# A change to a kernel

A Trainium2 kernel in Tile. Each change is traced through the code before it is run; then its result is given, and at the end why.

## The inputs

From the reference program:

~~~python
kernel_name = 'mk_seq_postln_d1_jaxref_r2_810fc7'
_drawn_inputs = setup_inputs
def setup_inputs(seed: int=0):
    np.random.seed(seed)
    _w = jnp.asarray
    def _L0_attn_setup():
        import jax, jax.numpy as jnp
        import numpy as np
        NUM_HEADS = 16
        key = jax.random.key(seed)
        kx, kq, kk, kv = jax.random.split(key, 4)
        N, S, D = (2, 2048, 512)
        scale = 1.0 / np.sqrt(D)
        x = jax.random.normal(kx, (N, S, D), dtype=jnp.float32)
        Wq = jax.random.normal(kq, (D, D), dtype=jnp.float32) * scale
        Wk = jax.random.normal(kk, (D, D), dtype=jnp.float32) * scale
        Wv = jax.random.normal(kv, (D, D), dtype=jnp.float32) * scale
        return {'x': x, 'Wq': Wq, 'Wk': Wk, 'Wv': Wv}
    _L0_attn_in = _L0_attn_setup()
    def _L0_ffn_setup():
        import jax, jax.numpy as jnp
        import numpy as np
        MAX_VAL = 100.0
        key = jax.random.key(seed)
        k1, k2, k3 = jax.random.split(key, 3)
        B, S, D_IN, D_OUT = (4, 4096, 512, 512)
        x = jax.random.normal(k1, (B, S, D_IN), dtype=jnp.float32)
        weights = jax.random.normal(k2, (D_OUT, D_IN), dtype=jnp.float32)
        scale = jnp.ones((D_OUT,), dtype=jnp.float32)
        bias = jax.random.normal(k3, (D_OUT,), dtype=jnp.float32)
        return {'x': x, 'weights': weights, 'scale': scale, 'bias': bias}
    _L0_ffn_in = _L0_ffn_setup()
    _d = {'L0_attn_x': _L0_attn_in['x'], 'L0_attn_Wq': _L0_attn_in['Wq'], 'L0_attn_Wk': _L0_attn_in['Wk'], 'L0_attn_Wv': _L0_attn_in['Wv'], 'L0_ffn_weights': _L0_ffn_in['weights'], 'L0_ffn_scale': _L0_ffn_in['scale'], 'L0_ffn_bias': _L0_ffn_in['bias']}
    _x0 = _d['L0_attn_x']
    _d['L0_attn_x'] = jax.random.normal(jax.random.fold_in(jax.random.key(seed), 1), (4, 2048, 512), dtype=_x0.dtype)
    del _x0
    return _d
def setup_inputs(seed=0):
    import zlib
    import numpy as np
    out = dict(_drawn_inputs(seed))
    spreads = {'L0_ffn_scale': (1.0, 0.2)}
    factors = {}
    for name, (base, spread) in spreads.items():
        noise = np.random.default_rng([zlib.crc32(name.encode()), seed]).standard_normal(out[name].shape)
        drawn = base * np.exp(spread * noise) if base else spread * noise
        out[name] = jnp.asarray(drawn.astype(out[name].dtype))
    for name, factor in factors.items():
        out[name] = (out[name] * factor).astype(out[name].dtype)
    return out
~~~

## The kernel

This version passes the check below.

~~~python
import math
from collections import defaultdict
from contextlib import ExitStack
import concourse.bass as bass
import concourse.tile as tile
from concourse import mybir
from concourse.bass import ds, ts
from concourse.masks import make_identity
from concourse._compat import with_exitstack
F32 = mybir.dt.float32
BF16 = mybir.dt.bfloat16
AF = mybir.ActivationFunctionType
ALU = mybir.AluOpType
AX = mybir.AxisListType
PSUM = bass.MemoryType.PSUM
@with_exitstack
def kernel_body(
    ctx: ExitStack,
    tc: tile.TileContext,
    x: bass.AP,
    wq: bass.AP,
    wk: bass.AP,
    wv: bass.AP,
    w_ffn: bass.AP,
    ffn_scale: bass.AP,
    ffn_bias: bass.AP,
    out: bass.AP,
):
    nc = tc.nc
    B, S, D = x.shape
    P = 128
    H = 16
    HD = D // H
    HG = 4
    NG = H // HG
    DC = D // P
    QB = 512
    NQB = S // QB
    NTQ = QB // P
    NT = S // P
    NKB = S // QB
    EPS = 1e-5
    MAX_VAL = 100.0
    SM_SCALE = 1.0 / math.sqrt(HD)
    STEPS = NQB * NT
    LEAD = NT + 2
    ctx.enter_context(tc.manual_schedule())
    const = ctx.enter_context(tc.tile_pool(name="const", bufs=1))
    xpool = ctx.enter_context(tc.tile_pool(name="xpool", bufs=NQB))
    stage = ctx.enter_context(tc.tile_pool(name="stage", bufs=4))
    xtpool = ctx.enter_context(tc.tile_pool(name="xtpool", bufs=NQB))
    kpool = ctx.enter_context(tc.tile_pool(name="kpool", bufs=2))
    qpool = ctx.enter_context(tc.tile_pool(name="qpool", bufs=3))
    vpool = ctx.enter_context(tc.tile_pool(name="vpool", bufs=2))
    ppool = ctx.enter_context(tc.tile_pool(name="ppool", bufs=3))
    apool = ctx.enter_context(tc.tile_pool(name="apool", bufs=2))
    work = ctx.enter_context(tc.tile_pool(name="work", bufs=2))
    once = ctx.enter_context(tc.tile_pool(name="once", bufs=1))
    small = ctx.enter_context(tc.tile_pool(name="small", bufs=2))
    psum = ctx.enter_context(tc.tile_pool(name="psum", bufs=1, space=PSUM))
    ps = psum.tile([P, 8, QB], F32, name="ps")
    SINGLE, SUMS = 6, 7
    free = list(range(7))
    def pairs(s):
        return [2 * ((s + i) % 3) for i in range(3)]
    def begin_step(s):
        X, Y, Z = pairs(s)
        free[:] = [Z, Z + 1, SINGLE, X, X + 1, Y, Y + 1]
    def bank(cols=QB):
        i = free.pop(0)
        free.append(i)
        return ps[:, i, :cols]
    def bank3(a, b):
        return bank(a * b).rearrange("p (a b) -> p a b", a=a)
    ident = const.tile([P, P], F32, name="ident")
    make_identity(nc, ident)
    ident_bf = const.tile([P, P], BF16, name="ident_bf")
    nc.vector.tensor_copy(ident_bf, ident)
    ones_bf = const.tile([P, P], BF16, name="ones_bf")
    nc.vector.memset(ones_bf, 1.0)
    ones = const.tile([P, HD], F32, name="ones")
    nc.vector.memset(ones, 1.0)
    power = const.tile([P, NTQ], F32, name="power")
    nc.vector.memset(power, -0.5)
    split = [const.tile([P, NTQ, HG, HD], BF16, name=f"split{i}") for i in range(2)]
    for t in split:
        nc.gpsimd.memset(t, 0.0)
    def load_weight(w, name):
        raw = xpool.tile([P, DC, D], F32, tag="xg", name=f"raw_{name}")
        nc.scalar.dma_start(out=raw, in_=w.rearrange("(c p) i -> p c i", p=P))
        return raw
    def transpose_weight(raw, name):
        wt = const.tile([P, DC, D], F32, name=f"{name}T")
        for ic in range(DC):
            pt = bank3(DC, P)
            for oc in range(DC):
                nc.tensor.transpose(pt[:, oc, :], raw[:, oc, ts(ic, P)], ident)
            nc.scalar.copy(wt[:, ic, :].rearrange("p (c o) -> p c o", c=DC), pt)
        return wt
    raws = {n: load_weight(w, n) for n, w in (("wk", wk), ("wq", wq), ("wv", wv), ("ws", w_ffn))}
    scale_t = const.tile([P, DC], F32, name="scale_t")
    nc.sync.dma_start(out=scale_t, in_=ffn_scale.rearrange("(c p) -> p c", p=P))
    bias_bc = const.tile([P, D], F32, name="bias_bc")
    nc.sync.dma_start(out=bias_bc, in_=ffn_bias.partition_broadcast(P))
    wkT = transpose_weight(raws["wk"], "wk")
    wqT = transpose_weight(raws["wq"], "wq")
    wvT = transpose_weight(raws["wv"], "wv")
    ws = raws["ws"]
    nc.vector.tensor_scalar(ws, ws, 0.0, 2.0, ALU.is_ge, ALU.mult)
    for oc in range(DC):
        nc.vector.tensor_scalar(
            ws[:, oc, :], ws[:, oc, :], 1.0, scale_t[:, oc : oc + 1], ALU.subtract, ALU.mult
        )
    wsT = transpose_weight(ws, "ws")
    xT = {}
    xg = {}
    kT = {}
    qT = {}
    vv = {}
    negm = {}
    parts = {}
    acc = {}
    outs = {}
    def transpose_x(b, g, j):
        if j == 0:
            xT[b, g] = xtpool.tile([P, DC, QB], F32, tag="xT", name=f"xT_{b}_{g}")
        xs = stage.tile([P, D], F32, tag="xs", name="xs")
        nc.sync.dma_start(out=xs, in_=x[b, ds(g * QB + j * P, P), :])
        pt = bank3(DC, P)
        for c in range(DC):
            nc.tensor.transpose(pt[:, c, :], xs[:, ts(c, P)], ident)
        nc.scalar.copy(xT[b, g][:, :, ts(j, P)], pt)
    def load_x(b, g):
        xg[b, g] = xpool.tile([P, NTQ, D], F32, tag="xg", name=f"x_{b}_{g}")
        nc.sync.dma_start(
            out=xg[b, g], in_=x[b, ds(g * QB, QB), :].rearrange("(j p) d -> p j d", p=P)
        )
    def piece(lhs, rhs, dst):
        pp = bank(P)
        for c in range(DC):
            nc.tensor.matmul(
                pp, lhsT=lhs(c), rhs=rhs(c), start=(c == 0), stop=(c == DC - 1)
            )
        nc.scalar.copy(dst, pp)
    def tokens(n, t):
        return lambda c: xT[n // NG, t // NTQ][:, c, ts(t % NTQ, P)]
    def weights(wT, n):
        return lambda c: wT[:, c, ts(n % NG, P)]
    def project_k(n, t):
        if n not in kT:
            kT[n] = kpool.tile([P, S], F32, tag="kT", name="kT")
        piece(weights(wkT, n), tokens(n, t), kT[n][:, ts(t, P)])
    def project_q(n, t):
        qb, j = divmod(t, NTQ)
        if (n, qb) not in qT:
            qT[n, qb] = qpool.tile([P, QB], F32, tag="qT", name="qT")
        piece(weights(wqT, n), tokens(n, t), qT[n, qb][:, ts(j, P)])
    def project_v(n, t):
        if n not in vv:
            vv[n] = vpool.tile([P, NT, P], F32, tag="vv", name="vv")
        piece(tokens(n, t), weights(wvT, n), vv[n][:, t, :])
    def max_unit(s, n, qb, u):
        qc, kb = divmod(u, NKB)
        if u == 0:
            parts[n, qb] = small.tile([P, NTQ, HG, NKB], F32, tag="part", name="part")
        part = parts[n, qb]
        banks = free[:HG]
        for h in range(HG):
            rows = slice(h * HD, (h + 1) * HD)
            nc.tensor.matmul(
                ps[:, banks[h], :], lhsT=qT[n, qb][rows, ts(qc, P)], rhs=kT[n][rows, ts(kb, QB)],
                start=True, stop=True,
            )
        X, Y, Z = pairs(s)
        left = [i for i in (Y, Y + 1, Z, Z + 1, X, X + 1, SINGLE) if i in banks]
        while left:
            i = left.pop(0)
            h, k = banks.index(i), 1
            if left and i % 2 == 0 and left[0] == i + 1 and banks[h + 1 : h + 2] == [i + 1]:
                left.pop(0)
                k = 2
            nc.vector.tensor_reduce(
                part[:, qc, h : h + k, kb], ps[:, i : i + k, :], AX.X, ALU.max, negate=True
            )
    def max_parts(n, qb):
        part = parts.pop((n, qb))
        nm = ps[:, SINGLE, : NTQ * HG].rearrange("p (q h) -> p q h", h=HG)
        sp = split[qb % 2]
        nc.vector.tensor_reduce(nm, part, AX.X, ALU.min)
        for t in range(3):
            nc.vector.tensor_copy(sp[:, :, :, t], nm)
            if t < 2:
                nc.vector.tensor_tensor(nm, nm, sp[:, :, :, t], ALU.subtract)
    def max_rows(n, qb):
        sp = split[qb % 2]
        pt = bank(QB // 2).bitcast(BF16)
        for qc in range(NTQ):
            nc.tensor.transpose(
                pt[:, ts(qc, P)], sp[:, qc, :, :].rearrange("p h d -> p (h d)"), ident_bf
            )
        negm[n, qb] = small.tile([P, QB], BF16, tag="negm", name="negm")
        nc.vector.tensor_copy(negm[n, qb], pt)
    def scores(s, n, qb, kc):
        X, Y, Z = pairs(s)
        banks = [ps[:, i, :] for i in (X, X + 1, Y, Y + 1)]
        for h in range(HG):
            rows = slice(h * HD, (h + 1) * HD)
            nc.tensor.matmul(
                banks[h], lhsT=ones_bf[rows, :], rhs=negm[n, qb][rows, :],
                start=True, stop=False,
            )
        for h in range(HG):
            rows = slice(h * HD, (h + 1) * HD)
            nc.tensor.matmul(
                banks[h], lhsT=kT[n][rows, ts(kc, P)], rhs=qT[n, qb][rows, :],
                start=False, stop=True,
            )
        p = ppool.tile([P, HG, QB], F32, tag="p", name="p")
        for h, i in ((0, X), (2, Y)):
            nc.scalar.activation(p[:, h : h + 2, :], ps[:, i : i + 2, :], AF.Exp, scale=SM_SCALE)
        return p
    def weighted(n, qb, kc, p, before):
        po = ps[:, SUMS, :]
        for h in range(HG):
            cols = slice(h * HD, (h + 1) * HD)
            nc.tensor.matmul(
                po[cols, :], lhsT=vv[n][:, kc, cols], rhs=p[:, h, :],
                start=(kc == 0), stop=(kc == NT - 1),
            )
        if kc == 1:
            acc[n, qb] = apool.tile([P, HG, QB], F32, tag="acc", name="acc")
        if kc > 0:
            a = acc[n, qb]
            nc.gpsimd.tensor_tensor(a, before if kc == 1 else a, p, ALU.add)
        if kc == NT - 1:
            oT = once.tile([P, QB], F32, tag="oT", name="oT")
            nc.scalar.copy(oT, po)
            outs[n, qb] = oT
    def denominators(n, qb):
        a = acc.pop((n, qb))
        pd = bank()
        for h in range(HG):
            nc.tensor.matmul(
                pd[h * HD : (h + 1) * HD, :], lhsT=ones, rhs=a[:, h, :],
                start=True, stop=True,
            )
        nc.vector.reciprocal(pd, pd)
        o = once.tile([P, QB], F32, tag="o", name="o")
        nc.vector.tensor_tensor(o, outs.pop((n, qb)), pd, ALU.mult)
        outs[n, qb] = o
    def add_attention(n, qb):
        b, g = divmod(n, NG)
        o = outs.pop((n, qb))
        pt = bank3(NTQ, P)
        for t in range(NTQ):
            nc.tensor.transpose(pt[:, t, :], o[:, ts(t, P)], ident)
        cols = xg[b, qb][:, :, ts(g, P)]
        nc.vector.tensor_tensor(cols, cols, pt, ALU.add)
    class Finish:
        def __init__(self, b, g):
            self.b, self.g = b, g
            self.mv, self.rs, self.nb, self.nT = {}, {}, {}, {}
        def row(self, j):
            return xg[self.b, self.g][:, j, :]
        def stats(self, i, j):
            if j == 0:
                self.mv[i] = small.tile([P, NTQ, 2], F32, tag=f"mv{i}", name="mv")
            st = small.tile([P, 6], F32, tag="st", name="st")
            nc.vector.bn_stats(st, self.row(j))
            nc.vector.bn_aggr(self.mv[i][:, j, :], st)
        def rstd(self, i):
            ve = small.tile([P, NTQ], F32, tag="ve", name="ve")
            nc.vector.tensor_scalar(ve, self.mv[i][:, :, 1], EPS, None, ALU.add)
            self.rs[i] = small.tile([P, NTQ], F32, tag=f"rs{i}", name="rs")
            nc.gpsimd.tensor_tensor(self.rs[i], ve, power, ALU.pow)
        def shift(self, i):
            self.nb[i] = small.tile([P, NTQ], F32, tag=f"nb{i}", name="nb")
            nc.vector.scalar_tensor_tensor(
                self.nb[i], self.mv[i][:, :, 0], -1.0, self.rs[i], ALU.mult, ALU.mult
            )
        def norm(self, i, j):
            nc.scalar.activation(
                self.row(j), self.row(j), AF.Identity,
                bias=self.nb[i][:, j : j + 1], scale=self.rs[i][:, j : j + 1],
            )
        def turn(self, j):
            pt = bank3(DC, P)
            for c in range(DC):
                nc.tensor.transpose(pt[:, c, :], self.row(j)[:, ts(c, P)], ident)
            self.nT[j] = work.tile([P, DC, P], F32, tag="nT", name="nT")
            nc.scalar.copy(self.nT[j], pt)
        def ffn(self, j, half):
            cols = ts(half, D // 2)
            py = bank(D // 2)
            for c in range(DC):
                nc.tensor.matmul(
                    py, lhsT=self.nT[j][:, c, :], rhs=wsT[:, c, cols],
                    start=(c == 0), stop=(c == DC - 1),
                )
            nc.vector.tensor_tensor(py, py, bias_bc[:, cols], ALU.add)
            nc.vector.tensor_scalar(py, py, MAX_VAL, -MAX_VAL, ALU.min, ALU.max)
            dst = self.row(j)[:, cols]
            nc.vector.tensor_tensor(dst, dst, py, ALU.add)
        def store(self):
            nc.sync.dma_start(
                out=out[self.b, ds(self.g * QB, QB), :].rearrange("(j p) d -> p j d", p=P),
                in_=xg[self.b, self.g],
            )
    N = B * NG
    total = N * STEPS
    beside, behind = defaultdict(list), defaultdict(list)
    load = defaultdict(float)
    def at(step, f, *args, cost=0.0):
        (beside if cost else behind)[step].append(lambda: f(*args))
        load[step] += cost
    def between(first, last, f, *args, cost):
        step = min(range(first, last + 1), key=lambda s: (load[s], s))
        at(step, f, *args, cost=cost)
    for n in range(N):
        b, g = divmod(n, NG)
        s0 = n * STEPS
        for qb in range(NQB):
            first = s0 + NT * qb
            at(first - 3, max_parts, n, qb)
            at(first - 1, max_rows, n, qb, cost=0.3)
            last = first + NT - 1
            at(last + 3, denominators, n, qb, cost=1.0)
            at(last + 4, add_attention, n, qb, cost=0.6)
            if g == NG - 1:
                f = Finish(b, qb)
                for j in range(NTQ):
                    at(last + 5 + j, f.stats, 1, j)
                at(last + 8, f.rstd, 1)
                at(last + 10, f.shift, 1)
                for j in range(NTQ):
                    at(last + 10 + 3 * j, f.norm, 1, j)
                    at(last + 12 + 3 * j, f.turn, j, cost=0.5)
                    at(last + 13 + 3 * j, f.ffn, j, 0, cost=1.7)
                    at(last + 14 + 3 * j, f.ffn, j, 1, cost=1.7)
                    at(last + 14 + 3 * j, f.stats, 2, j)
                at(last + 24, f.rstd, 2)
                at(last + 26, f.shift, 2)
                for j in range(NTQ):
                    at(last + 26 + j, f.norm, 2, j)
                at(last + 29, f.store)
    for n in range(N):
        b, g = divmod(n, NG)
        s0 = n * STEPS
        ready = [s0 - STEPS + 1] * NQB
        if g == 0:
            for i in range(NQB):
                at(s0 + 16 * i - 2, load_x, b, i)
                start = s0 - STEPS + (2, 10, 20, 31)[i]
                for j in range(NTQ):
                    at(start + j, transpose_x, b, i, j, cost=0.5)
                ready[i] = start + NTQ + 1
        for t in range(NT):
            between(ready[t // NTQ], s0 - LEAD - 1, project_k, n, t, cost=1.0)
        for t in range(NT):
            qb, j = divmod(t, NTQ)
            last = s0 + NT * qb - LEAD + NTQ * j - 1
            if g == NG - 1:
                last = min(last, s0 + (0, 9, 19, 30)[qb])
            between(max(s0 + NT * (qb - 2), s0 - 40), last, project_q, n, t, cost=1.0)
        for t in range(NT):
            between(max(s0 - 40, ready[t // NTQ]), s0 - 1, project_v, n, t, cost=1.0)
    held = before = None
    lo, hi = min(beside), max(max(beside), max(behind))
    for s in range(lo, hi + 1):
        now = None
        begin_step(s)
        if 0 <= s < total:
            n, at_n = divmod(s, STEPS)
            qb, kc = divmod(at_n, NT)
            now = (n, qb, kc, scores(s, n, qb, kc))
        for f in beside[s]:
            f()
        if 0 <= s + LEAD < total:
            n, at_n = divmod(s + LEAD, STEPS)
            max_unit(s, n, *divmod(at_n, NT))
        if held is not None:
            weighted(*held, before)
            before = held[3]
        held = now
        for f in behind[s]:
            f()
_INS = [
    "L0_attn_x",
    "L0_attn_Wq",
    "L0_attn_Wk",
    "L0_attn_Wv",
    "L0_ffn_weights",
    "L0_ffn_scale",
    "L0_ffn_bias",
]
_OUTS = [((4, 2048, 512), "float32")]
def kernel(**inputs):
    import numpy as _np
    import concourse.bacc as _bacc
    import concourse.tile as _tile
    from concourse import mybir as _mybir
    from concourse.bass_utils import run_bass_kernel_spmd as _run
    nc = _bacc.Bacc("TRN2", target_bir_lowering=False, num_devices=1)
    arrays, args = {}, []
    for name in _INS:
        a = _np.ascontiguousarray(inputs[name])
        arrays[f"in_{name}_dram"] = a
        args.append(nc.dram_tensor(f"in_{name}_dram", a.shape, _mybir.dt.from_np(a.dtype), kind="ExternalInput").ap())
    for i, (shape, dtype) in enumerate(_OUTS):
        dt = _mybir.dt.from_np(_np.dtype(dtype))
        args.append(nc.dram_tensor(f"out_{i}_dram", shape, dt, kind="ExternalOutput").ap())
    with _tile.TileContext(nc) as tc:
        kernel_body(tc, *args)
    r = _run(nc, [arrays], core_ids=[0])
    got = tuple(r.results[0][f"out_{i}_dram"] for i in range(len(_OUTS)))
    return got[0]
~~~

## The check

Each version is built for the chip and then run in the instruction-level simulator with its race detector on. The run must end, and the outputs must be finite and agree with the reference within bounds. A version can fail by a data race, a semaphore race, a deadlock, NaN or inf, wrong values, a read of memory that it has not written, or a refusal by the build. The simulator fills memory that was never written with NaN and refuses most reads of bytes that still belong to an earlier tile. Tile gives a tile its slot at its first write; tiles of one tag take their slots in the order in which the code first writes them, while other ready work may be reordered; a deadlock over slots is found when the kernel is built.

## Change 1, to the kernel above

~~~diff
--- before.py
+++ after.py
@@ -43,11 +43,14 @@
     MAX_VAL = 100.0
     SM_SCALE = 1.0 / math.sqrt(HD)
     STEPS = NQB * NT
+    THIRDS = (0, 172, 344, D)
     LEAD = NT + 2
     ctx.enter_context(tc.manual_schedule())
     const = ctx.enter_context(tc.tile_pool(name="const", bufs=1))
-    xpool = ctx.enter_context(tc.tile_pool(name="xpool", bufs=NQB))
+    xpool = ctx.enter_context(tc.tile_pool(name="xpool", bufs=2))
     stage = ctx.enter_context(tc.tile_pool(name="stage", bufs=4))
+    cpool = ctx.enter_context(tc.tile_pool(name="cpool", bufs=2))
+    dram = ctx.enter_context(tc.tile_pool(name="dram", bufs=1, space=bass.MemoryType.DRAM))
     xtpool = ctx.enter_context(tc.tile_pool(name="xtpool", bufs=NQB))
     kpool = ctx.enter_context(tc.tile_pool(name="kpool", bufs=2))
     qpool = ctx.enter_context(tc.tile_pool(name="qpool", bufs=3))
@@ -60,18 +63,24 @@
     psum = ctx.enter_context(tc.tile_pool(name="psum", bufs=1, space=PSUM))
     ps = psum.tile([P, 8, QB], F32, name="ps")
     SINGLE, SUMS = 6, 7
-    free = list(range(7))
+    used = []
+    order = list(range(7))
     def pairs(s):
         return [2 * ((s + i) % 3) for i in range(3)]
     def begin_step(s):
         X, Y, Z = pairs(s)
-        free[:] = [Z, Z + 1, SINGLE, X, X + 1, Y, Y + 1]
+        used.clear()
+        order[:] = [Z, Z + 1, SINGLE] + ([] if 0 <= s < total else [X, X + 1, Y, Y + 1])
     def bank(cols=QB):
-        i = free.pop(0)
-        free.append(i)
+        i = order[len(used) % len(order)]
+        used.append(i)
         return ps[:, i, :cols]
     def bank3(a, b):
         return bank(a * b).rearrange("p (a b) -> p a b", a=a)
+    def max_banks(s):
+        X, Y, Z = pairs(s)
+        fresh = [i for i in (Z, Z + 1, SINGLE) if i not in used]
+        return (fresh + [X, X + 1] + [i for i in (Z, Z + 1, SINGLE) if i in used])[:HG]
     ident = const.tile([P, P], F32, name="ident")
     make_identity(nc, ident)
     ident_bf = const.tile([P, P], BF16, name="ident_bf")
@@ -86,7 +95,10 @@
     for t in split:
         nc.gpsimd.memset(t, 0.0)
     def load_weight(w, name):
-        raw = xpool.tile([P, DC, D], F32, tag="xg", name=f"raw_{name}")
+        if name == "ws":
+            raw = xpool.tile([P, DC, D], F32, tag="xg", name="raw_ws")
+        else:
+            raw = ppool.tile([P, DC, D], F32, tag="p", name=f"raw_{name}")
         nc.scalar.dma_start(out=raw, in_=w.rearrange("(c p) i -> p c i", p=P))
         return raw
     def transpose_weight(raw, name):
@@ -113,7 +125,10 @@
         )
     wsT = transpose_weight(ws, "ws")
     xT = {}
+    xin = {}
+    res = {}
     xg = {}
+    xc = {}
     kT = {}
     qT = {}
     vv = {}
@@ -121,20 +136,18 @@
     parts = {}
     acc = {}
     outs = {}
+    rec = {}
+    def load_x(b, g, j):
+        xin[b, g, j] = xs = stage.tile([P, D], F32, tag="xs", name="xs")
+        nc.sync.dma_start(out=xs, in_=x[b, ds(g * QB + j * P, P), :])
     def transpose_x(b, g, j):
         if j == 0:
             xT[b, g] = xtpool.tile([P, DC, QB], F32, tag="xT", name=f"xT_{b}_{g}")
-        xs = stage.tile([P, D], F32, tag="xs", name="xs")
-        nc.sync.dma_start(out=xs, in_=x[b, ds(g * QB + j * P, P), :])
+        xs = xin.pop((b, g, j))
         pt = bank3(DC, P)
         for c in range(DC):
             nc.tensor.transpose(pt[:, c, :], xs[:, ts(c, P)], ident)
-        nc.scalar.copy(xT[b, g][:, :, ts(j, P)], pt)
-    def load_x(b, g):
-        xg[b, g] = xpool.tile([P, NTQ, D], F32, tag="xg", name=f"x_{b}_{g}")
-        nc.sync.dma_start(
-            out=xg[b, g], in_=x[b, ds(g * QB, QB), :].rearrange("(j p) d -> p j d", p=P)
-        )
+        nc.vector.tensor_copy(xT[b, g][:, :, ts(j, P)], pt)
     def piece(lhs, rhs, dst):
         pp = bank(P)
         for c in range(DC):
@@ -164,7 +177,9 @@
         if u == 0:
             parts[n, qb] = small.tile([P, NTQ, HG, NKB], F32, tag="part", name="part")
         part = parts[n, qb]
-        banks = free[:HG]
+        banks = max_banks(s)
+        if n == qb == 0:
+            kb, qc = divmod(u, NTQ)
         for h in range(HG):
             rows = slice(h * HD, (h + 1) * HD)
             nc.tensor.matmul(
@@ -219,14 +234,14 @@
         for h, i in ((0, X), (2, Y)):
             nc.scalar.activation(p[:, h : h + 2, :], ps[:, i : i + 2, :], AF.Exp, scale=SM_SCALE)
         return p
-    def weighted(n, qb, kc, p, before):
-        po = ps[:, SUMS, :]
+    def weighted(n, qb, kc, p, some):
         for h in range(HG):
             cols = slice(h * HD, (h + 1) * HD)
             nc.tensor.matmul(
-                po[cols, :], lhsT=vv[n][:, kc, cols], rhs=p[:, h, :],
+                ps[cols, SUMS, some], lhsT=vv[n][:, kc, cols], rhs=p[:, h, some],
                 start=(kc == 0), stop=(kc == NT - 1),
             )
+    def add_up(n, qb, kc, p, before):
         if kc == 1:
             acc[n, qb] = apool.tile([P, HG, QB], F32, tag="acc", name="acc")
         if kc > 0:
@@ -234,7 +249,7 @@
             nc.gpsimd.tensor_tensor(a, before if kc == 1 else a, p, ALU.add)
         if kc == NT - 1:
             oT = once.tile([P, QB], F32, tag="oT", name="oT")
-            nc.scalar.copy(oT, po)
+            nc.scalar.copy(oT, ps[:, SUMS, :])
             outs[n, qb] = oT
     def denominators(n, qb):
         a = acc.pop((n, qb))
@@ -244,22 +259,47 @@
                 pd[h * HD : (h + 1) * HD, :], lhsT=ones, rhs=a[:, h, :],
                 start=True, stop=True,
             )
-        nc.vector.reciprocal(pd, pd)
-        o = once.tile([P, QB], F32, tag="o", name="o")
-        nc.vector.tensor_tensor(o, outs.pop((n, qb)), pd, ALU.mult)
-        outs[n, qb] = o
+        dT = once.tile([P, QB], F32, tag="dT", name="dT")
+        nc.vector.tensor_copy(dT, pd)
+        acc[n, qb] = dT
+    def turn_back(src):
+        pt = bank3(NTQ, P)
+        for t in range(NTQ):
+            nc.tensor.transpose(pt[:, t, :], src[:, ts(t, P)], ident)
+        return pt.rearrange("p t (h r) -> p t h r", h=HG)
+    def reciprocals(n, qb):
+        pd = turn_back(acc.pop((n, qb)))
+        rec[n, qb] = small.tile([P, NTQ, HG, 1], F32, tag="rec", name="rec")
+        nc.vector.reciprocal(rec[n, qb], pd[:, :, :, 0:1])
+    def load_columns(n, qb):
+        b, g = divmod(n, NG)
+        xc[n, qb] = cpool.tile([P, NTQ, P], F32, tag="xc", name="xc")
+        nc.sync.dma_start(
+            out=xc[n, qb],
+            in_=x[b, ds(qb * QB, QB), ts(g, P)].rearrange("(j p) d -> p j d", p=P),
+        )
     def add_attention(n, qb):
         b, g = divmod(n, NG)
-        o = outs.pop((n, qb))
-        pt = bank3(NTQ, P)
-        for t in range(NTQ):
-            nc.tensor.transpose(pt[:, t, :], o[:, ts(t, P)], ident)
-        cols = xg[b, qb][:, :, ts(g, P)]
-        nc.vector.tensor_tensor(cols, cols, pt, ALU.add)
+        pt = turn_back(outs.pop((n, qb)))
+        by = rec.pop((n, qb)).to_broadcast([P, NTQ, HG, HD])
+        nc.vector.tensor_tensor(pt, pt, by, ALU.mult)
+        cols = xc.pop((n, qb))
+        nc.vector.tensor_tensor(cols, cols, pt.rearrange("p t h r -> p t (h r)"), ALU.add)
+        if g == 0:
+            res[b, qb] = dram.tile([QB, D], F32, tag=f"res{qb}", name=f"res_{b}_{qb}", bufs=2)
+        nc.sync.dma_start(
+            out=res[b, qb][:, ts(g, P)].rearrange("(j p) d -> p j d", p=P), in_=cols
+        )
     class Finish:
         def __init__(self, b, g):
             self.b, self.g = b, g
             self.mv, self.rs, self.nb, self.nT = {}, {}, {}, {}
+        def load(self):
+            xg[self.b, self.g] = xpool.tile([P, NTQ, D], F32, tag="xg", name="xg")
+            nc.sync.dma_start(
+                out=xg[self.b, self.g],
+                in_=res.pop((self.b, self.g)).rearrange("(j p) d -> p j d", p=P),
+            )
         def row(self, j):
             return xg[self.b, self.g][:, j, :]
         def stats(self, i, j):
@@ -288,10 +328,10 @@
             for c in range(DC):
                 nc.tensor.transpose(pt[:, c, :], self.row(j)[:, ts(c, P)], ident)
             self.nT[j] = work.tile([P, DC, P], F32, tag="nT", name="nT")
-            nc.scalar.copy(self.nT[j], pt)
-        def ffn(self, j, half):
-            cols = ts(half, D // 2)
-            py = bank(D // 2)
+            nc.vector.tensor_copy(self.nT[j], pt)
+        def ffn(self, j, third):
+            cols = slice(THIRDS[third], THIRDS[third + 1])
+            py = bank(cols.stop - cols.start)
             for c in range(DC):
                 nc.tensor.matmul(
                     py, lhsT=self.nT[j][:, c, :], rhs=wsT[:, c, cols],
@@ -304,86 +344,122 @@
         def store(self):
             nc.sync.dma_start(
                 out=out[self.b, ds(self.g * QB, QB), :].rearrange("(j p) d -> p j d", p=P),
-                in_=xg[self.b, self.g],
+                in_=xg.pop((self.b, self.g)),
             )
     N = B * NG
     total = N * STEPS
-    beside, behind = defaultdict(list), defaultdict(list)
-    load = defaultdict(float)
-    def at(step, f, *args, cost=0.0):
-        (beside if cost else behind)[step].append(lambda: f(*args))
-        load[step] += cost
-    def between(first, last, f, *args, cost):
-        step = min(range(first, last + 1), key=lambda s: (load[s], s))
-        at(step, f, *args, cost=cost)
-    for n in range(N):
-        b, g = divmod(n, NG)
-        s0 = n * STEPS
-        for qb in range(NQB):
-            first = s0 + NT * qb
-            at(first - 3, max_parts, n, qb)
-            at(first - 1, max_rows, n, qb, cost=0.3)
-            last = first + NT - 1
-            at(last + 3, denominators, n, qb, cost=1.0)
-            at(last + 4, add_attention, n, qb, cost=0.6)
-            if g == NG - 1:
-                f = Finish(b, qb)
-                for j in range(NTQ):
-                    at(last + 5 + j, f.stats, 1, j)
-                at(last + 8, f.rstd, 1)
-                at(last + 10, f.shift, 1)
-                for j in range(NTQ):
-                    at(last + 10 + 3 * j, f.norm, 1, j)
-                    at(last + 12 + 3 * j, f.turn, j, cost=0.5)
-                    at(last + 13 + 3 * j, f.ffn, j, 0, cost=1.7)
-                    at(last + 14 + 3 * j, f.ffn, j, 1, cost=1.7)
-                    at(last + 14 + 3 * j, f.stats, 2, j)
-                at(last + 24, f.rstd, 2)
-                at(last + 26, f.shift, 2)
-                for j in range(NTQ):
-                    at(last + 26 + j, f.norm, 2, j)
-                at(last + 29, f.store)
+    behind = defaultdict(list)
+    tasks = {"small": [], "big": []}
+    done = {}
+    def at(step, f, *args):
+        behind[step].append(lambda: f(*args))
+    def task(kind, first, last, f, *args, after=None, gap=1):
+        tasks[kind].append((last, first, len(tasks[kind]), f, args, after, gap))
+        return kind, len(tasks[kind]) - 1
+    def finish(b, qb, a, every):
+        f = Finish(b, qb)
+        at(a, f.load)
+        for j in range(NTQ):
+            at(a + 3 + j // 2, f.stats, 1, j)
+        at(a + 4, f.rstd, 1)
+        at(a + 6, f.shift, 1)
+        for j in range(NTQ):
+            t = a + 7 + every * j
+            at(t, f.norm, 1, j)
+            turned = task("small", t + 1, t + 3, f.turn, j)
+            for k in range(3):
+                task("big", t + 2, t + max(every, 6), f.ffn, j, k, after=turned)
+            at(t + max(every, 6), f.stats, 2, j)
+        e = a + 7 + every * (NTQ - 1) + max(every, 6)
+        at(e, f.rstd, 2)
+        at(e + 2, f.shift, 2)
+        for j in range(NTQ):
+            at(e + 2 + j // 2, f.norm, 2, j)
+        at(e + 3, f.store)
+    turned = {}
+    start = -LEAD - 9
     for n in range(N):
         b, g = divmod(n, NG)
         s0 = n * STEPS
         ready = [s0 - STEPS + 1] * NQB
-        if g == 0:
-            for i in range(NQB):
-                at(s0 + 16 * i - 2, load_x, b, i)
-                start = s0 - STEPS + (2, 10, 20, 31)[i]
-                for j in range(NTQ):
-                    at(start + j, transpose_x, b, i, j, cost=0.5)
-                ready[i] = start + NTQ + 1
+        for i in range(NQB):
+            if g:
+                break
+            first = start if n == 0 else s0 - STEPS + (2, 10, 20, 31)[i]
+            last = -LEAD + NTQ * i - 2 if n == 0 else first + 2 * NTQ
+            for j in range(NTQ):
+                at(max(first - 3, start - 1), load_x, b, i, j)
+                turned[b, i, j] = task("small", first, last, transpose_x, b, i, j)
+            ready[i] = first
         for t in range(NT):
-            between(ready[t // NTQ], s0 - LEAD - 1, project_k, n, t, cost=1.0)
-        for t in range(NT):
-            qb, j = divmod(t, NTQ)
-            last = s0 + NT * qb - LEAD + NTQ * j - 1
+            i, j = divmod(t, NTQ)
+            free = s0 - STEPS + 1 if n else start
+            task("big", max(free, ready[i]), s0 - LEAD - 1 + i * (1 if n else NTQ),
+                 project_k, n, t, after=turned[b, i, j])
+            last = s0 + NT * i - LEAD + NTQ * j - 1
+            if n == 0 and i == 0:
+                last = -LEAD - 1
             if g == NG - 1:
-                last = min(last, s0 + (0, 9, 19, 30)[qb])
-            between(max(s0 + NT * (qb - 2), s0 - 40), last, project_q, n, t, cost=1.0)
-        for t in range(NT):
-            between(max(s0 - 40, ready[t // NTQ]), s0 - 1, project_v, n, t, cost=1.0)
+                last = min(last, s0 + (0, 9, 19, 30)[i])
+            task("big", max(s0 + NT * (i - 2), start), last, project_q, n, t,
+                 after=turned[b, i, j])
+            task("big", max(s0 - STEPS + 2, ready[i], start), s0 + t if n == 0 else s0 - 1,
+                 project_v, n, t, after=turned[b, i, j])
+        for qb in range(NQB):
+            first = s0 + NT * qb
+            last = first + NT - 1
+            at(first - 3, max_parts, n, qb)
+            task("small", first - 1, first - 1, max_rows, n, qb)
+            at(last + 2, load_columns, n, qb)
+            d = task("big", last + 4, last + 7, denominators, n, qb)
+            r = task("small", last + 5, last + 9, reciprocals, n, qb, after=d)
+            task("small", last + 6, last + 11, add_attention, n, qb, after=r)
+            if g == NG - 1:
+                if b < B - 1:
+                    finish(b, qb, (b + 1) * NG * STEPS + qb * STEPS + 4, 13)
+                else:
+                    finish(b, qb, last + 13, 3)
+    def choose(s):
+        chosen = []
+        for kind in ("small", "big"):
+            some = sorted(t for t in tasks[kind] if t[1] <= s and t[2] not in gone[kind])
+            some = [t for t in some if t[5] is None or done.get(t[5], s) + t[6] <= s]
+            must = [t for t in some if t[0] <= s]
+            for t in must or some[:1]:
+                gone[kind].add(t[2])
+                done[kind, t[2]] = s
+                chosen.append(t)
+        return chosen
+    gone = {"small": set(), "big": set()}
     held = before = None
-    lo, hi = min(beside), max(max(beside), max(behind))
-    for s in range(lo, hi + 1):
+    s = start - 1
+    while s < total or len(gone["big"]) < len(tasks["big"]) or s <= max(behind):
         now = None
         begin_step(s)
         if 0 <= s < total:
             n, at_n = divmod(s, STEPS)
             qb, kc = divmod(at_n, NT)
             now = (n, qb, kc, scores(s, n, qb, kc))
-        for f in beside[s]:
-            f()
-        if 0 <= s + LEAD < total:
-            n, at_n = divmod(s + LEAD, STEPS)
-            max_unit(s, n, *divmod(at_n, NT))
+        fillers = choose(s)
+        for t in fillers:
+            t[3](*t[4])
+        if fillers or (held is not None and held[2] in (0, NT - 1)):
+            cut = (slice(0, 0), slice(0, QB))
+        else:
+            cut = (slice(0, QB - P), slice(QB - P, QB))
+        for i in range(2):
+            if held is not None and cut[i].stop > cut[i].start:
+                weighted(*held, cut[i])
+            if i == 0 and 0 <= s + LEAD < total:
+                n, at_n = divmod(s + LEAD, STEPS)
+                max_unit(s, n, *divmod(at_n, NT))
         if held is not None:
-            weighted(*held, before)
+            add_up(*held, before)
             before = held[3]
         held = now
         for f in behind[s]:
             f()
+        s += 1
 _INS = [
     "L0_attn_x",
     "L0_attn_Wq",
~~~

### Trace

1. Hunks in order.
 - `THIRDS` is added; `xpool` goes from 4 to 2 slots; `cpool` (2) and a DRAM pool appear.
 - `free` becomes `used`/`order`; `max_banks` is new.
 - Raw wk/wq/wv move to tag `p`; raw ws stays in `xg`.
 - `load_x` now loads `xs`; `transpose_x` pops it; two PSUM evacuations move to Vector.
 - `max_unit` swaps its loop order for n=qb=0.
 - `weighted` is cut by columns; `add_up` is split off.
 - The reciprocal is taken after a transpose; `xc`, `res` and `Finish.load` carry the residual through DRAM.
 - `ffn` goes in thirds.
 - The static schedule becomes `task`/`choose`, with `finish(b, qb, a, every)`.

2. PSUM banks. With X,Y,Z = 0,2,4, `order` is 4,5,6. If all three are used, `max_banks` gives 0,1,4,5; if none, 4,5,6,0. There are always four distinct banks, never 7. Bank 0 holds scores that `activation` reads earlier in program order, and all sit in the one tile `ps`, so the write after read is tracked. The pairing test requires `banks[h + 1 : h + 2] == [i + 1]`, so `part` columns match their banks. Closed.

3. Accumulation in bank 7. Could a column cut lose the `start` clear? The Trainium skill's PSUM page says the clear covers the whole 2 KiB bank per quadrant. For kc 0 and 15, `cut` is `(slice(0, 0), slice(0, QB))`, one full pass. For kc 1 to 14 the halves 0:384 and 384:512 carry no start and both run, so every column accumulates once. The four heads are in four quadrants. Closed.

4. Denominators. `lhsT=ones` gives 32 equal rows per head. After `turn_back`, `pd[:, :, :, 0:1]` is [128,4,4,1], and the broadcast to [128,4,4,32] matches `pt`. Each Vector operation has at most one PSUM input and writes F32. `dT` is written at last+4..7 and read by last+9; the next write is at last+20 or later. Closed.

5. First-trip deadlines. LEAD=18, start=-27. Transposes of group i are due at -20+4i and `project_k` at -19+4i; `max_unit` reads block kb from -18+4kb thanks to the swapped `divmod`. All four `project_q` of qb 0 are due at -19. `project_v` t is due at step t, and `weighted` reads it at t+1. Middle trip: for n>0, K block i is due at s0-19+i, read at s0-18+i. The xT slots are reused from offsets 2,10,20,31 and last read no later than 0,9,19,30. Closed.

6. `xs` slots. All sixteen first loads are issued at step -28 with 4 slots. The fifth waits on the sync queue for the first transpose. Transposes sort by (last, first, index), which is load order, and need no later sync DMA. In-order queues can drain this.

7. Residual. `res` has one tag per qb, with `bufs=2`. The g=0..3 stores each fill 128 columns, so all 512 are written before `Finish.load`; the latest `add_attention` is last+11 and the load of the last batch is last+13. Earlier batches load later still. A DMA reading what another wrote needs the completion semaphore, and the DRAM tile gives that dependency. Closed.

8. Space. `xpool` frees 16 KiB, `cpool` adds 4 KiB, and `o` is replaced by `dT` of equal size. The total shrinks.

9. `xg` slots, now 2. For b<3, a=(b+1)·256+64·qb+4 and every=13: e=a+7+39+13=a+59, store at a+62, before the next load at a+64. The first trip is a=260, store 322, next load 324. One live tile at a time, so this part closes. `raw_ws` is gone long before.

10. Does the change to `finish(b, qb, last + 13, 3)` keep to two tiles? For b=3, last=975+16·qb, so loads are at 988, 1004, 1020, 1036. Here e=a+7+9+6=a+22, and the stores are at a+25: 1013, 1029, 1045, 1061. The tile of b=2, qb=3 has a=768+192+4=964, e=1023, store 1026.
 - Live at 1004: (2,3) from 964 to 1026, and (3,0) from 988 to 1013.
 - `Finish.load` of (3,1) at 1004 asks for a third slot.

11. Can the third load simply wait, as `xs` did? It is `nc.sync.dma_start(out=xg[...])` in `behind[1004]`. The nearest release is the store of (3,0), also `nc.sync.dma_start`, in `behind[1013]`, later on the same queue. The one for (2,3) is at 1026. In program order the load blocks the queue and the releasing store stands behind it. Vector has the same ring: `stats` of (3,1) at 1007 waits for that load, while `ffn` of (3,0) for j=3, whose norm is at 988+7+9=1004, has Vector work from 1006 to 1010 that must precede the store. So two queues close the cycle.

12. Could ready work pass the blocked load? Only if the store and the Vector operations of (3,0) are moved ahead of it. The kernel enters `tc.manual_schedule()`, whose name says that the written order holds; its exact effect is not in the printed lines. Were reordering allowed, order within tag `xg` would still be kept. This is the one uncertainty.

13. Remaining places. `nT` has 2 slots: with every=3, `ffn` j ends by t+6 and turn j+2 comes at t+7 or later. The loop ends properly, since `max(behind)` only grows to the current s. The thirds 172, 172, 168 cover 512 columns.

14. Weighing. Arithmetic, flags, banks and deadlines hold. The overlap at step 1004, three live `xg` tiles against two slots with the releasing store behind the load on the same queue, is certain if written order is kept, and would be found at the build. The forecast is a deadlock, with a pass as the alternative should the builder reorder around the blocked load.

Verdict before the run: it deadlocks (chance of passing: 36 in 100).

### Result

The version deadlocked.

~~~text
DeadlockException: Deadlock detected!
Tile xg_32198 (needed by I-32199, InstDMACopy from kernel.py::299) is waiting for a slot of tag 'xg' (without tag= or offset=, a tile's tag is its name) of pool 'xpool' (bufs=2); all of that tag's slots are held by xg_30933, xg_31666.
If the tiles on a line above must be live at the same time, raise bufs= for their tag or give some of them another tag.
  line 488, in kernel: with _tile.TileContext(nc) as tc:
~~~

## Trying a fix

Steps 10 and 11 found it: `xg_32198` is the tile of (3,1), loaded at step 1004; `xg_30933` and `xg_31666` are (2,3) and (3,0), stored at 1026 and 1013. `xpool` with bufs=2 is the fault; the tail needs three slots.

~~~diff
--- before.py
+++ after.py
@@ -48,5 +48,5 @@
     ctx.enter_context(tc.manual_schedule())
     const = ctx.enter_context(tc.tile_pool(name="const", bufs=1))
-    xpool = ctx.enter_context(tc.tile_pool(name="xpool", bufs=2))
+    xpool = ctx.enter_context(tc.tile_pool(name="xpool", bufs=3))
     stage = ctx.enter_context(tc.tile_pool(name="stage", bufs=4))
     cpool = ctx.enter_context(tc.tile_pool(name="cpool", bufs=2))
~~~

With three slots, the load at 1004 takes the one freed by (2,2) at 962, and those at 1020 and 1036 follow the stores at 1013 and 1029. SBUF stays about 4 KiB per partition below the passing kernel. The tail's `nT` tiles share two slots, but each third copy needs only an `ffn` of its own step. A hidden wrong value or race remains the risk; a pass is likely. Chance of passing: 86 in 100.

The patched version passed the check.

The run confirms that three `xg` slots remove the deadlock; the patched version was not run on a chip. The patch cures the fault, and gives back one of the two slots that the change freed. "takes the one freed by (2,2) at 962" rests on a choice of slot that no printed line shows; the count needs only that a slot is free at 1004. Matching ids to tiles is likewise inference.

## Why change 1 failed

A tile waits while all slots of its tag are held, as the message states. That the later store cannot pass the waiting load rests on `tc.manual_schedule()` and this result.

`finish` uses two schedules, `(b + 1) * NG * STEPS + qb * STEPS + 4` with `every` 13, and `last + 13` with `every` 3. The first alone keeps one tile live, the second alone two; only where they meet are three live. Before the change, four slots served the tag.

On a chip. The build stops while the instructions are being ordered, so no program exists and nothing reaches a chip.

The trace in hindsight. Steps 10 and 11 decided it: the overlap at 1004, then the releasing stores behind the load on the sync queue. Their numbers recount correctly.

One slip is in step 3: "For kc 1 to 14 the halves 0:384 and 384:512 carry no start and both run". That holds only when `fillers` is empty; otherwise those steps also take one full pass. Each column still accumulates once.

Step 13 is incomplete: it counts `nT` within one `Finish`, but (2,3) and (3,0) share that tag's two slots in the tail. The patched version passed all the same.

Step 12 rested on a guess about `tc.manual_schedule()`. The result settles that the store did not move ahead of the blocked load. The sixteen `xs` loads of step 6 were no obstacle: the message names only `xg`, and the patched version passed with them unchanged.

To carry over. When a change cuts the slots of a tag, or moves the steps at which its tiles are first written or last used, write out those steps, also where two schedules meet, and count the live tiles at each first write. Where they exceed the slots, that write waits; it deadlocks if each release that could serve it must itself wait for that write, by order on the same queue or through other queues.
